# A change to a kernel

A Trainium2 kernel in raw Bass. Each change is traced through the code before it is run; then its result is given, and at the end why.

## The inputs

From the reference program:

~~~python
kernel_name = 'mk_decoder_postln_d1_seqx_r4_9ede7a'
~~~

The reference program's inputs, by name, type and shape:

~~~text
x: float32 [4, 512, 512]
fside_BxS2xS2_0: float32 [4, 512, 512]
ctx_1024: float32 [4, 512, 256]
L0_attn_Wq: float32 [512, 512]
L0_attn_bq: float32 [512]
L0_attn_Wk: float32 [512, 512]
L0_attn_bk: float32 [512]
L0_attn_Wv: float32 [512, 512]
L0_attn_bv: float32 [512]
L0_attn_Wg: float32 [512, 512]
L0_attn_bg: float32 [512]
L0_attn_Wo: float32 [512, 512]
L0_attn_bo: float32 [512]
L0_ffn_gate_w: float32 [8, 512]
L0_ffn_w1: float32 [1408, 512]
L0_ffn_w3: float32 [1408, 512]
L0_ffn_w2: float32 [512, 1408]
L0_ffn_a1: float32 [8, 16, 512]
L0_ffn_b1: float32 [8, 1408, 16]
L0_ffn_a3: float32 [8, 16, 512]
L0_ffn_b3: float32 [8, 1408, 16]
L0_ffn_a2: float32 [8, 16, 1408]
L0_ffn_b2: float32 [8, 512, 16]
~~~

## The kernel

This version passes the check below. Parts that the changes do not touch are left out, as marked.

~~~python
from contextlib import ExitStack
import concourse.bass as bass
from concourse import mybir
F32 = mybir.dt.float32
F32R = mybir.dt.float32r
BF16 = mybir.dt.bfloat16
ALU = mybir.AluOpType
ACT = mybir.ActivationFunctionType
AX = mybir.AxisListType
P = 128
B = 4
T = 512
D = 512
H = 16
DK = D // H
CS = 64
TT = T // P
KT = D // P
GH = P // DK
NG = H // GH
E1 = DK + 1
# ... lines 22 to 29 left out
QT, PQ, PK, PV, AT, PG, OUT = ("qT", "q", "k", "v", "attT", "gate", "out")
MX, MW, RS, SS, XT0, XT1, SW, WT0, WT1 = ("amax_x", "amax_w", "1/s", "s", "xT0", "xT1", "w_scale", "wT0", "wT1")
OX = tuple(f"out{t}" for t in range(TT))
def section(t):
    linear, second = divmod(t, 2)
    half = ((MX, MW), (RS, SS)) if not second else \
        (((XT0, XT1, SW, WT0, WT1), (XT0, SW, WT0))[linear], OX)
    own = [(t, QT), (t + 1, PQ), (t + 1, PK), (t + 1, PV)]
    own += [(linear, item) for item in half[0]]
    own += [(t, AT), (t + 1, PG), (t, OUT)]
    return own + [(linear, item) for item in half[1]]
ORDER = [item for t in range(TT) for item in section(t)]
PER_BANK = len(ORDER) // RING
ATTENTION_ITEMS = (QT, PQ, PK, PV, AT, PG, OUT)
def present(iteration, place):
    t, item = ORDER[place]
    if item not in ATTENTION_ITEMS:
        return 1 <= iteration <= B
    if item in (PQ, PK, PV, PG):
# ... lines 49 to 66 left out
def moments(dve, stats, part, mean, var_eps, wait):
    dve.tensor_tensor(part[:, :, 0:2], stats[:, :, 1:3], stats[:, :, 4:6], ALU.add)
    wait(dve.tensor_tensor(part[:, :, 2], stats[:, :, 1], stats[:, :, 4], ALU.subtract))
    dve.tensor_scalar(mean, part[:, :, 0], 0.5, None, ALU.mult)
    dve.tensor_scalar(part[:, :, 3], part[:, :, 1], 1.0 / D, LN_EPS, ALU.mult, ALU.add)
    wait(dve.scalar_tensor_tensor(part[:, :, 4], part[:, :, 2], 0.25, part[:, :, 2], ALU.mult, ALU.mult))
    return dve.tensor_tensor(var_eps, part[:, :, 3], part[:, :, 4], ALU.add)
def attention_and_experts(nc, xT, x, wT, bias_rows, bias_parts, bias_pick, bo, rope, head_mask, ident_in,
                          w1, w2, x2_dram):
    with ExitStack() as ctx:
        def sb(name, shape, dt=F32):
            return ctx.enter_context(nc.sbuf_tensor(name, shape, dt))
        def sem(name):
            return ctx.enter_context(nc.semaphore(name))
        def sems(name):
            return [sem(name + "1"), sem(name + "2")]
        w_raw = sb("w_raw", [P, KT, D])
        w_hi = sb("w_hi", [P, 5, KT, D], F32R)
        w_lo = sb("w_lo", [P, 5, KT, D], F32R)
# ... lines 86 to 92 left out
        ropes = sb("ropes", [P, 2, TT, DK])
# ... lines 94 to 102 left out
        qk = sb("qk", [P, 2 * D])
        rot_a = sb("rot_a", [P, 2 * D])
        rot_b = sb("rot_b", [P, 2 * D])
        feat = sb("feat", [P, 2 * D])
        v_ext = sb("v_ext", [P, 2, H, E1])
# ... lines 108 to 110 left out
        rden = sb("rden", [P, 2, H])
# ... lines 112 to 119 left out
        rows = sb("rows", [P, 2, D])
        row_max = sb("row_max", [P, 2, TT])
        scale = sb("scale", [P, 2, TT])
        inverse = sb("inverse", [P, 2, TT])
        scaled = [sb("scaled_x", [P, TT, D]), sb("scaled_w", [P, TT, D])]
# ... lines 125 to 130 stand in the diff
        e_part = sb("e_part", [P, TT, 5])
        e_mean = sb("e_mean", [P, TT])
        e_rstd = sb("e_rstd", [P, 3, TT])
        ring = [ctx.enter_context(nc.psum_tensor(f"ring{i}", [P, 512], F32)) for i in range(RING)]
# ... lines 135 to 141 stand in the diff
        bias_ready = sem("bias_ready")
        ones_ready = sem("ones_ready")
        v_ones_ready = sem("v_ones_ready")
        xT_loaded = sems("xT_loaded")
        x_loaded = sem("x_loaded")
# ... lines 147 to 149 left out
        drained = [sem(f"drained{i}") for i in range(RING)]
        rot_a_ready = sem("rot_a_ready")
        rot_b_ready = sem("rot_b_ready")
        rotated = sem("rotated")
        neg_ready = sem("neg_ready")
        exp_ready = sem("exp_ready")
        feat_ready = sem("feat_ready")
# ... lines 157 to 194 left out
        def place(iteration, key):
            n = ORDER.index(key)
            if isinstance(iteration, int):
# ... lines 198 to 201 left out
        def slot(b, t, item):
            if item in (PQ, PK, PV, PG):
                return place(b - 1, (TT, item)) if t == 0 else place(b, (t, item))
            return place(b, (t, item))
        def tile_no(b, t):
            return b * TT + t + 1
        def ahead(b, t, n):
            return b + (t + n) // TT, (t + n) % TT
        def following(b, t):
            return ahead(b, t, 1)
        def exists(b, t):
            return not isinstance(b, int) or tile_no(b, t) <= B * TT
        def has_next(b, t):
            return exists(*following(b, t))
        def has_expert(b):
            return not isinstance(b, int) or b > 0
# ... lines 218 to 222 left out
        def expert_tokens(i, which):
            return (x1, act_in)[which] if i == 0 else w_raw
        block = ctx.enter_context(nc.Block())
        @block.sync
        def _(sp):
            for t in range(2):
# ... lines 229 to 237 stand in the diff
                C = CHANNELS[which]
                if which:
                    sp.wait_ge(scaled_ready[0], 2 * e + 2)
                elif not (isinstance(e, int) and e == 0):
                    sp.wait_ge(scaled_ready[1], 2 * e)
                sp.dma_start(w_raw[:, :, 0:C], (w1, w2)[which][bass.ts(e, D), :]
                             .rearrange("(t p) d -> p t d", p=P)).then_inc(ew_loaded[which], 16)
            def store_x2(e):
                sp.wait_ge(e_normed, (e + 1) * TT)
                sp.dma_start(x2_dram[bass.ts(e, T), :].rearrange("(t p) d -> p t d", p=P),
                             gu[:, :, :]).then_inc(x2_stored, 16)
            def body(b):
# ... lines 250 to 254 left out
                if has_next(b, TT - 1):
                    sp.wait_ge(normed, b * TT + TT)
                    sp.dma_start(x_tok[:, :, :], x[bass.ts(b + 1, T), :]
                                 .rearrange("(t p) d -> p t d", p=P)).then_inc(x_loaded, 16)
            iterations(sp, body)
            load_w(B - 1, 1)
            store_x2(B - 1)
            sp.wait_ge(x2_stored, 16 * B)
        @block.gpsimd
        def _(pool):
            for s in range(2):
                pool.memset(v_ext[:, s, :, DK:E1], 1.0).then_inc(v_ones_ready, 1)
            pool.wait_ge(consts_loaded, CONSTS)
            def split(b, t):
                pool.wait_ge(xhi_ready, tile_no(b, t))
# ... lines 270 to 290 stand in the diff
                pool.tensor_tensor(x_tok[:, t, :], x_tok[:, t, :], bo_bc[:, :], ALU.add).then_inc(xres_ready, 1)
            def diagonals(e, which):
                kc = CHANNELS[which] // P
                pool.wait_ge(s_ready[which], e + 1)
                if isinstance(e, int) and e == 0:
                    pool.wait_ge(consts_loaded, CONSTS)
                for i in range(2):
                    pool.tensor_tensor(diag[:, i, 0:kc, :],
                                       ident[:, :].unsqueeze(1).to_broadcast([P, kc, P]),
                                       small[:, 3 - i, 0:kc].unsqueeze(2).to_broadcast([P, kc, P]),
                                       ALU.mult).then_inc(diag_ready[which], 1)
            def scale_channels(e, which):
                C = CHANNELS[which]
                for i, item in enumerate((RS, SS)):
                    k, _, done, _ = place(e + 1, (which, item))
                    if (which, i) == (0, 0) and not (isinstance(e, int) and e == 0):
                        pool.wait_ge(x2_stored, 16 * e)
                    pool.wait_ge(drained[k], done)
                    pool.tensor_tensor(scaled[i][:, :, 0:C], expert_tokens(i, which)[:, :, 0:C],
                                       rows[:, i, 0:C].unsqueeze(1).to_broadcast([P, TT, C]),
                                       ALU.mult).then_inc(scaled_ready[which], 1)
            def scales_diagonal(e, which):
                pool.wait_ge(scale_ready[which], 2 * e + 2)
                pool.tensor_tensor(diag[:, 0, :, :],
                                   ident[:, :].unsqueeze(1).to_broadcast([P, KT, P]),
                                   scale[:, 1, :].unsqueeze(2).to_broadcast([P, KT, P]),
                                   ALU.mult).then_inc(sw_diag_ready[which], 1)
            def expert_residual(e):
# ... lines 319 to 321 left out
                pool.tensor_tensor(gu[:, :, :], gu[:, :, :], x1[:, :, :], ALU.add).then_inc(summed, 1)
# ... lines 323 to 325 left out
            def body(b):
                for t in range(TT):
# ... lines 328 to 331 left out
                    if has_next(b, t):
                        rotate(*following(b, t))
# ... lines 334 to 347 left out
        def _(act):
            for dst, src in ((bias_part[:, :], bias_parts), (att[:, :], bias_rows),
                             (gate[:, :], bias_pick), (ident[:, :], ident_in), (mask[:, :], head_mask),
                             (ropes[:, :, :, :], rope), (bo_bc[:, :], bo)):
                act.dma_start(dst, src).then_inc(consts_loaded, 16)
            def x_hi(b, t):
                act.wait_ge(xT_loaded[t % 2], 16 * (b * 2 + t // 2 + 1))
                if not (isinstance(b, int) and tile_no(b, t) <= 2):
                    k, _, done, _ = slot(*ahead(b, t, -2), PG)
                    act.wait_ge(filled[k], done)
                act.activation(xT_hi[:, t % 2, :, :], xT_raw[:, t % 2, :, :], ACT.Copy).then_inc(xhi_ready, 1)
            def load_xT(b, t):
                act.wait_ge(xlo_ready, tile_no(b, t) - 2)
                act.dma_start(xT_raw[:, t % 2, :, :], xT[:, bass.ds(b * T + t * P, P)]
                              .rearrange("(k p) t -> p k t", p=P)).then_inc(xT_loaded[t % 2], 16)
# ... lines 363 to 377 stand in the diff
                k, _, done, step = slot(b, t, PV)
                act.wait_ge(filled[k], done)
                act.wait_ge(s_updated, 2 * (tile_no(b, t) - 1))
                if t < 2:
                    act.wait_ge(v_ones_ready, 2)
                act.activation(v_ext[:, t % 2, :, 0:DK], ring[k][:, :].rearrange("p (h e) -> p h e", e=DK),
                               ACT.Copy).then_inc(drained[k], step)
            def gate_out(b, t):
                k, _, done, step = slot(b, t, PG)
                act.wait_ge(filled[k], done)
                if isinstance(b, int) and b == 0 and t == 0:
                    act.wait_ge(bias_ready, 2)
# ... lines 390 to 397 stand in the diff
                act.wait_ge(num_ready, 2 * (tile_no(b, t) - 1))
                act.activation(q_T[:, :, :], ring[k][:, :].rearrange("p (g t) -> p g t", g=NG), ACT.Copy)\
                    .then_inc(drained[k], step)
            def attT_hi(b, t):
                k, _, done, _ = slot(b, t, AT)
                act.wait_ge(filled[k], done)
                if not (isinstance(b, int) and tile_no(b, t) == 1):
                    before = ahead(b, t, -1)
                    k_out, _, done, _ = slot(*before, OUT)
                    act.wait_ge(filled[k_out], done)
                act.activation(att_hi[:, :, :], ring[k][:, :].rearrange("p (g t) -> p g t", g=KT), ACT.Copy)\
# ... lines 409 to 413 left out
            def channel_rows(e, which):
                C = CHANNELS[which]
                for i, item in enumerate((RS, SS)):
                    k, _, done, step = place(e + 1, (which, item))
                    act.wait_ge(filled[k], done)
                    act.activation(rows[:, i, 0:C], ring[k][:, 0:C], ACT.Copy).then_inc(drained[k], step)
            def quantised(e, which, i):
                C = CHANNELS[which]
                act.wait_ge(clamped[which], 2 * e + i + 1)
                act.activation(q[i][:, :, 0:C], scaled[i][:, :, 0:C], ACT.Copy, bias=-ROUND)\
                    .then_inc(q_ready[which], 1)
            def transposed_out(e, which, i):
                for j in range(CHANNELS[which] // P // 2):
                    k, _, done, step = place(e + 1, (which, ((XT0, XT1), (WT0, WT1))[i][j]))
                    act.wait_ge(filled[k], done)
                    act.activation(qT[i][:, 2 * j:2 * j + 2, :],
                                   ring[k][:, :].bitcast(BF16).rearrange("p (c t) -> p c t", c=2),
                                   ACT.Copy).then_inc(drained[k], step)
            def scales_row(e, which):
                k, _, done, step = place(e + 1, (which, SW))
                act.wait_ge(filled[k], done)
                act.activation(rows[:, 0, :], ring[k][:, :], ACT.Copy).then_inc(drained[k], step)
# ... lines 436 to 443 left out
                scales_row(e, which)
                transposed_out(e, which, 1)
            def expert_deviation(e):
                act.wait_ge(e_var_ready, e + 1)
                act.activation(e_rstd[:, 1, :], e_rstd[:, 0, :], ACT.Sqrt).then_inc(e_std_ready, 1)
# ... lines 449 to 459 stand in the diff
                    expert, more = has_expert(b), has_next(b, t)
                    qT_out(b, t)
                    if more:
                        qk_out(*following(b, t), PQ)
                    if expert and t == 2:
                        silu(b - 1)
                    if more:
                        qk_out(*following(b, t), PK)
                        v_out(*following(b, t))
# ... lines 469 to 471 left out
                    if more:
                        gate_out(*following(b, t))
                        exponential(*following(b, t))
# ... lines 475 to 493 left out
        def _(dve):
# ... lines 495 to 502 left out
            dve.tensor_tensor(att[:, :], att[:, :], hi.bitcast(F32), ALU.subtract).then_inc(bias_hi_ready, 1)
            dve.tensor_scalar(feat[:, 0:D], hi.bitcast(F32), bias_part[:, 0:1], None, ALU.mult)\
                .then_inc(bias_hi_ready, 1)
            dve.wait_ge(bias_hi_ready, 3)
            dve.scalar_tensor_tensor(bias_hl[:, :], att[:, :], bias_part[:, 1:2], feat[:, 0:D],
# ... lines 508 to 525 stand in the diff
                dve.wait_ge(num_ready, 2 * (tile_no(b, t) - 1))
                dve.tensor_tensor(s_bd[:, c, :, :].rearrange("p (a g) n -> p a g n", a=2),
                                  s_ps[:, :, 0:2 * GE].rearrange("p a (g n) -> p a g n", g=2),
                                  mask[:, :].unsqueeze(1).unsqueeze(1).to_broadcast([P, 2, 2, GE]),
                                  ALU.mult).then_inc(s_masked, 1)
            def attend(b, t):
                dve.wait_ge(num_ready, 2 * tile_no(b, t))
                n4 = n_ps[:, :, 0:2 * GE].rearrange("p a (h e) -> p a h e", e=E1)
                dve.tensor_scalar(rden[:, 0, :].rearrange("p (a h) -> p a h", a=2), n4[:, :, :, DK],
                                  DEN_EPS, 2.0, ALU.add, ALU.mult).then_inc(den_ready, 1)
                k, _, done, _ = slot(b, t, PG)
                dve.wait_ge(drained[k], done)
                if not (isinstance(b, int) and tile_no(b, t) == 1):
                    before = ahead(b, t, -1)
                    k, _, done, _ = slot(*before, AT)
                    dve.wait_ge(filled[k], done)
                for a in range(2):
                    half = bass.ts(a, D // 2)
                    dve.scalar_tensor_tensor(att[:, half].rearrange("p (h e) -> p h e", e=DK),
                                             gate[:, half].rearrange("p (h e) -> p h e", e=DK), 1.0,
                                             n4[:, a, :, 0:DK], ALU.add, ALU.mult).then_inc(gated, 1)
                dve.wait_ge(den_ready, tile_no(b, t))
                dve.reciprocal(rden[:, 1, :], rden[:, 0, :]).then_inc(rden_ready, 1)
                dve.wait_ge(rden_ready, tile_no(b, t))
                dve.wait_ge(gated, 2 * tile_no(b, t))
                att3 = att[:, :].rearrange("p (h e) -> p h e", e=DK)
                dve.tensor_tensor(att3, att3, rden[:, 1, :].unsqueeze(2).to_broadcast([P, H, DK]), ALU.mult)\
                    .then_inc(att_ready, 1)
            def attT_lo(b, t):
                k, _, _, step = slot(b, t, AT)
                dve.wait_ge(att_hi_ready, tile_no(b, t))
                dve.tensor_tensor(att_lo[:, :, :], ring[k][:, :].rearrange("p (g t) -> p g t", g=KT),
                                  att_hi[:, :, :].bitcast(F32), ALU.subtract).then_inc(drained[k], step)
            def add_residual(b, t):
                k, _, done, step = slot(b, t, OUT)
                dve.wait_ge(filled[k], done)
                dve.wait_ge(xres_ready, tile_no(b, t))
                dve.tensor_tensor(x_tok[:, t, :], ring[k][:, :], x_tok[:, t, :], ALU.add).then_inc(drained[k], step)
# ... lines 564 to 576 left out
            def normalise(b):
# ... lines 578 to 582 left out
                for t in range(TT):
                    dve.tensor_scalar(x1[:, t, :], x_tok[:, t, :], mean[:, t:t + 1], rstd[:, 2, t:t + 1],
                                      ALU.subtract, ALU.mult).then_inc(normed, 1)
# ... lines 586 to 596 left out
            def channel_ratio(e, which):
                C, kc = CHANNELS[which], CHANNELS[which] // P
                link = linked(e, which, 0)
                for i, item in enumerate((MX, MW)):
                    k, _, done, step = place(e + 1, (which, item))
# ... lines 602 to 607 left out
                dve.tensor_tensor(small[:, 1, 0:kc], amax[:, 0, 0:kc], small[:, 0, 0:kc], ALU.mult)\
# ... lines 609 to 615 left out
            def quantise(e, which, i):
                C = CHANNELS[which]
                out = scaled[i]
# ... lines 619 to 622 left out
                dve.tensor_scalar(scale[:, i, :], row_max[:, i, :], Q_EPS, 1.0 / QMAX, ALU.max, ALU.mult)\
# ... lines 624 to 626 left out
                for t in range(TT):
                    dve.tensor_scalar(out[:, t, 0:C], out[:, t, 0:C], inverse[:, i, t:t + 1], ROUND,
                                      ALU.mult, ALU.add).then_inc(shifted[which], 1)
# ... lines 630 to 632 left out
            def linear_out(e, which):
                k, _, done, _ = place(e + 1, (which, SW))
                dve.wait_ge(drained[k], done)
                for t in range(TT):
                    k, _, done, step = place(e + 1, (which, OX[t]))
                    dve.wait_ge(filled[k], done)
                    dve.scalar_tensor_tensor(gu[:, t, :], ring[k][:, :], scale[:, 0, t:t + 1], rows[:, 0, :],
                                             ALU.mult, ALU.mult).then_inc(drained[k], step)
            def activated(e):
                dve.wait_ge(silu_ready, e + 1)
                dve.tensor_tensor(act_in[:, :, :], sl[:, :, 0:D // 2], gu[:, :, D // 2:D], ALU.mult)\
# ... lines 644 to 651 left out
                    .then_inc(e_var_ready, 1)
            def expert_normalise(e):
                dve.wait_ge(e_std_ready, e + 1)
                dve.reciprocal(e_rstd[:, 2, :], e_rstd[:, 1, :]).then_inc(e_rstd_ready, 1)
                dve.wait_ge(e_rstd_ready, e + 1)
# ... lines 657 to 664 stand in the diff
                for t in range(TT):
                    which, second = divmod(t, 2)
                    if expert and not second:
                        if which:
                            activated(b - 1)
                        channel_top(b - 1, which, 0)
                    elif expert:
                        quantise(b - 1, which, 0)
                    mask_state(b, t, 1)
                    if expert and not second:
                        channel_top(b - 1, which, 1)
# ... lines 676 to 689 stand in the diff
                        linear_out(b - 1, which)
                    if has_next(b, t):
                        mask_state(*following(b, t), 0)
                variance(b)
                if expert:
# ... lines 695 to 713 left out
        def _(pe):
            def project(b, t, item):
                k, free, _, step = slot(b, t, item)
                i = (PQ, PK, PV, PG).index(item)
                if item == PQ:
                    pe.wait_ge(xlo_ready, tile_no(b, t))
                pe.wait_ge(drained[k], free)
                pe.matmul(ring[k][:, :], pick[:, i, :], bias_hl[:, :], start=True, stop=False)
                for c in range(KT):
                    last = matmul_split(pe, ring[k][:, :], xT_hi[:, t % 2, c, :], xT_lo[:, t % 2, c, :],
                                        w_hi[:, i, c, :], w_lo[:, i, c, :], False, c == KT - 1)
# ... lines 725 to 731 stand in the diff
                last.then_inc(filled[k], step)
            def update_state(b, t, c):
# ... lines 734 to 739 stand in the diff
                    first = t == 0 and c == 0 and g % 2 == 0
                    last = pe.matmul(s_ps[:, g // 2, (g % 2) * GE:(g % 2 + 1) * GE],
                                     feat[rows_c, D + g * P:D + (g + 1) * P],
                                     v_ext[rows_c, t % 2, g * GH:(g + 1) * GH, :].rearrange("p h e -> p (h e)"),
                                     start=first, stop=True, skip_group_check=True)
                last.then_inc(s_updated, 1)
            def numerators(b, t, c):
                pe.wait_ge(s_masked, 2 * (tile_no(b, t) - 1) + c + 1)
                if c == 0:
                    k, _, done, _ = slot(b, t, QT)
                    pe.wait_ge(drained[k], done)
                    pe.wait_ge(gated, 2 * (tile_no(b, t) - 1))
                    pe.wait_ge(den_ready, tile_no(b, t) - 1)
# ... lines 753 to 757 left out
            def att_transposed(b, t):
                k, free, _, step = slot(b, t, AT)
                pe.wait_ge(att_ready, tile_no(b, t))
                pe.wait_ge(drained[k], free)
                for g in range(NG):
                    last = pe.transpose(ring[k][:, bass.ts(g, P)], att[:, bass.ts(g, P)], ident[:, :])
                last.then_inc(filled[k], step)
            def output(b, t):
                k, free, _, step = slot(b, t, OUT)
                k_at, _, done, _ = slot(b, t, AT)
                pe.wait_ge(drained[k_at], done)
                pe.wait_ge(drained[k], free)
                for c in range(KT):
                    last = matmul_split(pe, ring[k][:, :], att_hi[:, c, :], att_lo[:, c, :],
                                        w_hi[:, 4, c, :], w_lo[:, 4, c, :], c == 0, c == KT - 1)
                last.then_inc(filled[k], step)
            def maxima(e, which):
                for i, item in enumerate((MX, MW)):
                    k, free, _, step = place(e + 1, (which, item))
                    pe.wait_ge(top_ready[which], 2 * e + i + 1)
                    pe.wait_ge(drained[k], free)
                    for c in range(CHANNELS[which] // P):
                        last = pe.transpose(ring[k][:, bass.ts(c, P)], top[:, i, bass.ts(c, P)], ident[:, :])
                    last.then_inc(filled[k], step)
            def channel_rows(e, which):
                C = CHANNELS[which]
                for i, item in enumerate((RS, SS)):
                    k, free, _, step = place(e + 1, (which, item))
# ... lines 786 to 789 left out
            def transposed(e, which, i):
                pe.wait_ge(q_ready[which], 2 * e + i + 1)
                for j in range(CHANNELS[which] // P // 2):
                    k, free, _, step = place(e + 1, (which, ((XT0, XT1), (WT0, WT1))[i][j]))
                    pe.wait_ge(drained[k], free)
                    half = ring[k][:, :].bitcast(BF16).rearrange("p (c t m) -> p c t m", c=2, t=TT)
                    for c in range(2):
                        for t in range(TT):
                            last = pe.transpose(half[:, c, t, :], q[i][:, t, bass.ts(2 * j + c, P)],
# ... lines 799 to 808 left out
            def linear(e, which):
# ... lines 810 to 814 left out
                for t in range(TT):
                    k, free, _, step = place(e + 1, (which, OX[t]))
                    pe.wait_ge(drained[k], free)
                    for c in range(kc):
                        last = pe.matmul(ring[k][:, :], qT[0][:, c, bass.ts(t, P)], qT[1][:, c, :],
# ... lines 820 to 825 left out
            for i, item in enumerate((PQ, PK, PV, PG)):
                pe.wait_ge(w_lo_ready, i + 1)
                project(0, 0, item)
            pe.wait_ge(w_lo_ready, 5)
            def body(b):
                for t in range(TT):
                    which, second = divmod(t, 2)
                    expert, more = has_expert(b), has_next(b, t)
                    q_transposed(b, t)
                    update_state(b, t, 0)
                    if more:
                        project(*following(b, t), PQ)
                    numerators(b, t, 0)
                    update_state(b, t, 1)
                    if more:
                        project(*following(b, t), PK)
                    numerators(b, t, 1)
                    if more:
                        project(*following(b, t), PV)
# ... lines 845 to 847 left out
                    if more:
                        project(*following(b, t), PG)
# ... lines 850 to 864 left out
UP = 2 * D + 2 * P
DOWN = P + D
RAW = 3
FAR = -3.0e38
XC0, U0, UM0, MT, WB0, PREPARED = 0, 4, 8, 12, 13, 15
def mixture(nc, x2_dram, a13g, stream, b2T, ident_in, descending, out_dram):
    with ExitStack() as ctx:
        def sb(name, shape, dt=F32):
            return ctx.enter_context(nc.sbuf_tensor("f_" + name, shape, dt))
        def sem(name):
            return ctx.enter_context(nc.semaphore("f_" + name))
# ... lines 876 to 886 left out
        w_raw = sb("w_raw", [P, RAW, UP + DOWN])
# ... lines 888 to 933 left out
        drained = [sem(f"drained{i}") for i in range(2)]
# ... lines 935 to 939 left out
        exp_ready = sem("exp_ready")
# ... lines 941 to 961 left out
        def slot(b, n):
            return n % 2, b * ((PREPARED + 1 - n % 2) // 2) + n // 2
# ... lines 964 to 974 left out
        def _(sp):
            for dst, src in ((ident[:, :], ident_in), (desc[:, :], descending),
                             (a_raw[:, :, :], a13g.rearrange("(k p) n -> p k n", p=P)), (b2_raw[:, :], b2T)):
                sp.dma_start(dst, src).then_inc(consts_loaded, 16)
            def load_x2(b):
                sp.dma_start(x2[:, :, :], x2_dram[bass.ts(b, T), :].rearrange("(t p) d -> p t d", p=P))\
                    .then_inc(x2_loaded, 16)
            def load_x3(b):
                sp.dma_start(x3[:, :, :], x2_dram[bass.ts(b, T), :].rearrange("(t p) d -> p t d", p=P))\
                    .then_inc(x3_loaded, 16)
            def store(b):
                sp.wait_ge(normed, b * TT + TT)
                sp.dma_start(out_dram[bass.ts(b, T), :].rearrange("(t p) d -> p t d", p=P), x3[:, :, :])\
# ... lines 988 to 990 left out
            with sp.Fori(0, B - 1) as b:
                for n in (XC0 + KT - 2, XC0 + KT - 1):
                    k, before = slot(b, n)
                    sp.wait_ge(filled[k], before + 1)
                load_x2(b + 1)
                store(b)
                sp.wait_ge(out_stored, 16 * b + 16)
                load_x3(b + 1)
            store(B - 1)
            sp.wait_ge(out_stored, 16 * B)
        @block.gpsimd
        def _(pool):
            def gate(b, f, choice):
# ... lines 1004 to 1006 left out
                pool.tensor_tensor(gated[:, choice, :], silu[:, choice, :], weightT[:, choice, :], ALU.mult)\
                    .then_inc(gated_ready, 1)
            def total(b, f):
                pool.wait_ge(act_ready, 2 * tiles(b, f))
                pool.wait_ge(act_lo_ready, 2 * (tiles(b, f) - 1))
                pool.tensor_tensor(act[:, 2, :], act[:, 0, :], act[:, 1, :], ALU.add).then_inc(sum_ready, 1)
            def split_up(b, f):
                pool.wait_ge(up_hi_ready, tiles(b, f))
                pool.tensor_tensor(up_lo[:, f % 2, :], w_raw[:, f % RAW, 0:UP], up_hi[:, f % 2, :].bitcast(F32),
                                   ALU.subtract).then_inc(up_lo_ready, 1)
            def split_down(b, f):
                pool.wait_ge(down_hi_ready, tiles(b, f))
                pool.tensor_tensor(down_lo[:, f % 3, :], w_raw[:, f % RAW, UP:UP + DOWN],
                                   down_hi[:, f % 3, :].bitcast(F32), ALU.subtract).then_inc(down_lo_ready, 1)
            def prepare(b):
# ... lines 1022 to 1025 left out
                for k in range(2):
                    kk, n = slot(b, WB0 + k)
# ... lines 1028 to 1036 left out
            def close(b, following):
                if following:
                    following(b + 1)
            batches(pool, prepare, hidden, close)
        @block.scalar
        def _(sc):
            def fetch(b, f):
# ... lines 1044 to 1046 left out
                sc.dma_start(w_raw[:, f % RAW, :], stream[f, :, :]).then_inc(streamed[f % RAW], 16)
            PER = [len(range(r, FT, RAW)) for r in range(RAW)]
            def split_up(b, f):
# ... lines 1050 to 1052 left out
                sc.activation(up_hi[:, f % 2, :], w_raw[:, r, 0:UP], ACT.Copy).then_inc(up_hi_ready, 1)
            def split_down(b, f):
                r = f % RAW
                sc.wait_ge(z_done, tiles(b, f - 3) if f >= 3 else b * FT)
                sc.activation(down_hi[:, f % 3, :], w_raw[:, r, UP:UP + DOWN], ACT.Copy).then_inc(down_hi_ready, 1)
            sc.wait_ge(consts_loaded, 64)
            sc.activation(a_hi[:, :, :], a_raw[:, :, :], ACT.Copy).then_inc(consts_ready, 1)
            sc.activation(b2_hi[:, :], b2_raw[:, :], ACT.Copy).then_inc(consts_ready, 1)
            def x_hi(b):
                for c in range(KT):
                    k, n = slot(b, XC0 + c)
                    sc.wait_ge(filled[k], n + 1)
                    sc.activation(xT_hi[:, c, :], h_ps[k][:, :], ACT.Copy).then_inc(xT_hi_ready, 1)
# ... lines 1066 to 1070 left out
            def softmax_exp(b):
                sc.wait_ge(gap_ready, b + 1)
                sc.activation(soft[:, 1, :], soft[:, 0, :], ACT.Exp).then_inc(exp_ready, 1)
            def masked_out(b):
                for a in range(4):
                    k, n = slot(b, UM0 + a)
                    sc.wait_ge(filled[k], n + 1)
                    sc.activation(umT_hi[:, a, :], h_ps[k][:, :], ACT.Copy).then_inc(um_hi_ready, 1)
                k, n = slot(b, MT)
                sc.wait_ge(filled[k], n + 1)
                sc.wait_ge(z_masked, 2 * b)
                sc.activation(maskT[:, :, :], h_ps[k][:, :].bitcast(BF16).rearrange("p (a t) -> p a t", a=2),
                              ACT.Copy).then_inc(drained[k], 1)
                for a in range(2):
                    k, n = slot(b, WB0 + a)
                    sc.wait_ge(filled[k], n + 1)
                    sc.activation(weightT[:, a, :], h_ps[k][:, :], ACT.Copy).then_inc(drained[k], 1)
            def z_split(b):
                sc.wait_ge(z_summed, b + 1)
                sc.activation(z_hi[:, :], zm[:, 2, :], ACT.Copy).then_inc(z_hi_ready, 1)
# ... lines 1091 to 1100 left out
            def hidden(b):
                for f in range(FT):
# ... lines 1103 to 1111 left out
                    sc.activation(act_hi[:, 0, :], act[:, 1, :], ACT.Copy).then_inc(act_hi_ready, 1)
                    sc.wait_ge(sum_ready, tiles(b, f))
                    sc.activation(act_hi[:, 1, :], act[:, 2, :], ACT.Copy).then_inc(act_hi_ready, 1)
# ... lines 1115 to 1117 left out
            def close(b, following):
                if following:
# ... lines 1120 to 1125 left out
                if following:
# ... lines 1127 to 1130 left out
        def _(dve):
# ... lines 1132 to 1145 left out
            def x_lo(b):
                for c in range(KT):
                    k, n = slot(b, XC0 + c)
# ... lines 1149 to 1151 left out
            def choose(b):
                link = waiter(step_done, b * 13)
                for t in range(TT):
                    k, n = slot(b, U0 + t)
                    dve.wait_ge(filled[k], n + 1)
                    dve.tensor_copy(ax[:, t, :], h_ps[k][:, 0:NU]).then_inc(drained[k], 1)
                k, n = slot(b, U0 + TT - 1)
# ... lines 1159 to 1179 left out
            def mask(b):
# ... lines 1181 to 1187 left out
                for a in range(2):
                    dve.tensor_copy(masks[:, a, :, :, :],
                                    coef[:, a, :, :].unsqueeze(3).to_broadcast([P, TT, E, R])).then_inc(masks_ready, 1)
                dve.wait_ge(exp_ready, b + 1)
                dve.tensor_scalar(soft[:, 2, :], soft[:, 1, :], 1.0, None, ALU.add).then_inc(weight_ready, 1)
# ... lines 1193 to 1195 left out
                dve.tensor_tensor(weight[:, 1, :], soft[:, 1, :], weight[:, 0, :], ALU.mult).then_inc(weight_ready, 1)
# ... lines 1197 to 1221 left out
            def mask_z(b):
# ... lines 1223 to 1227 left out
                dve.tensor_tensor(zm[:, 2, :], zm[:, 0, :], zm[:, 1, :], ALU.add).then_inc(z_summed, 1)
# ... lines 1229 to 1232 left out
            def normalise(b):
                dve.wait_ge(x3_loaded, 16 * b + 16)
                for t in range(TT):
                    dve.wait_ge(y_ready, b * TT + t + 1)
                    dve.tensor_tensor(x3[:, t, :], y_ps[t][:, :], x3[:, t, :], ALU.add).then_inc(y_added, 1)
# ... lines 1238 to 1244 left out
                for t in range(TT):
                    dve.tensor_scalar(x3[:, t, :], x3[:, t, :], mean[:, t:t + 1], rstd[:, 2, t:t + 1],
                                      ALU.subtract, ALU.mult).then_inc(normed, 1)
# ... lines 1248 to 1258 left out
        def _(pe):
# ... lines 1260 to 1327 left out
            def masked_transposed(b):
# ... lines 1329 to 1338 left out
                half = h_ps[k][:, :].bitcast(BF16).rearrange("p (a t m) -> p a t m", a=2, t=TT)
# ... lines 1340 to 1390 left out
def host_arrays(inputs):
# ... lines 1392 to 1396 left out
    sin, cos = np.sin(ang), np.cos(ang)
# ... lines 1398 to 1420 left out
    return dict(
# ... lines 1422 to 1426 left out
        wT=np.stack([inputs[f"L0_attn_W{c}"].T for c in "qkvgo"]),
# ... lines 1428 to 1443 left out
~~~

## The check

Each version is built for the chip and then run in the instruction-level simulator with its race detector on. The run must end, and the outputs must be finite and agree with the reference within bounds. A version can fail by a data race, a semaphore race, a deadlock, NaN or inf, wrong values, a read of memory that it has not written, or a refusal by the build. The simulator fills memory that was never written with NaN and refuses most reads of bytes that still belong to an earlier tile.

## Change 1, to the kernel above

~~~diff
--- before.py
+++ after.py
@@ -125,6 +125,7 @@
         q = [sb("qx", [P, TT, D], BF16), sb("qw", [P, TT, D], BF16)]
         qT = [sb("qxT", [P, KT, T], BF16), sb("qwT", [P, KT, D], BF16)]
         gu = scaled[0]
+        staging = [w_raw, scaled[0], scaled[1]]
         sl = scaled[1]
         act_in = sb("act_in", [P, TT, D // 2])
         e_stats = stats
@@ -135,7 +136,7 @@
         s_ps = ctx.enter_context(nc.psum_tensor("s_ps", [P, 2, 512], F32))
         n_ps = ctx.enter_context(nc.psum_tensor("n_ps", [P, 2, 512], F32))
         consts_loaded = sem("consts_loaded")
-        w_loaded = sem("w_loaded")
+        w_loaded = [sem(f"w_loaded{i}") for i in range(5)]
         w_hi_ready = sem("w_hi_ready")
         w_lo_ready = sem("w_lo_ready")
         bias_hi_ready = sem("bias_hi_ready")
@@ -229,9 +230,10 @@
                 sp.dma_start(xT_raw[:, t, :, :], xT[:, bass.ts(t, P)]
                              .rearrange("(k p) t -> p k t", p=P)).then_inc(xT_loaded[t], 16)
             for i in range(5):
-                if i:
-                    sp.wait_ge(w_lo_ready, i)
-                sp.dma_start(w_raw[:, :, :], wT[i].rearrange("(k p) n -> p k n", p=P)).then_inc(w_loaded, 16)
+                if i >= 3:
+                    sp.wait_ge(w_lo_ready, i - 2)
+                sp.dma_start(staging[i % 3][:, :, :], wT[i].rearrange("(k p) n -> p k n", p=P))\
+                    .then_inc(w_loaded[i], 16)
             sp.dma_start(x_tok[:, :, :], x[0:T, :].rearrange("(t p) d -> p t d", p=P)).then_inc(x_loaded, 16)
             sp.wait_ge(w_lo_ready, 5)
             def load_w(e, which):
@@ -270,21 +272,22 @@
                 pool.tensor_tensor(xT_lo[:, t % 2, :, :], xT_raw[:, t % 2, :, :],
                                    xT_hi[:, t % 2, :, :].bitcast(F32), ALU.subtract).then_inc(xlo_ready, 1)
             def rotate(b, t):
-                for item in (PQ, PK):
+                sin = ropes[:, 1, t, :].rearrange("p (i two) -> p i two", two=2)
+                for i, item in enumerate((PQ, PK)):
                     k, _, done, _ = slot(b, t, item)
                     pool.wait_ge(drained[k], done)
-                pool.wait_ge(feat_ready, tile_no(b, t) - 1)
-                q4 = qk[:, :].rearrange("p (h i two) -> p h i two", i=DK // 2, two=2)
-                b4 = rot_b[:, :].rearrange("p (h i two) -> p h i two", i=DK // 2, two=2)
-                cos = ropes[:, 0, t, :].unsqueeze(1).to_broadcast([P, 2 * H, DK])
-                sin = ropes[:, 1, t, :].rearrange("p (i two) -> p i two", two=2)
-                pool.tensor_tensor(rot_a[:, :].rearrange("p (h i) -> p h i", i=DK),
-                                   qk[:, :].rearrange("p (h i) -> p h i", i=DK), cos, ALU.mult)\
-                    .then_inc(rot_a_ready, 1)
-                for two in range(2):
-                    pool.tensor_tensor(b4[:, :, :, two], q4[:, :, :, 1 - two],
-                                       sin[:, :, two].unsqueeze(1).to_broadcast([P, 2 * H, DK // 2]),
-                                       ALU.mult).then_inc(rot_b_ready, 1)
+                    pool.wait_ge(feat_ready, 2 * (tile_no(b, t) - 1) + i)
+                    q4 = qk[:, bass.ts(i, D)].rearrange("p (h i two) -> p h i two", i=DK // 2, two=2)
+                    b4 = rot_b[:, bass.ts(i, D)].rearrange("p (h i two) -> p h i two", i=DK // 2, two=2)
+                    for two in range(2):
+                        pool.tensor_tensor(b4[:, :, :, two], q4[:, :, :, 1 - two],
+                                           sin[:, :, two].unsqueeze(1).to_broadcast([P, H, DK // 2]),
+                                           ALU.mult).then_inc(rot_b_ready, 1)
+                    if i == 0:
+                        pool.tensor_tensor(rot_a[:, 0:D].rearrange("p (h i) -> p h i", i=DK),
+                                           qk[:, 0:D].rearrange("p (h i) -> p h i", i=DK),
+                                           ropes[:, 0, t, :].unsqueeze(1).to_broadcast([P, H, DK]), ALU.mult)\
+                            .then_inc(rot_a_ready, 1)
             def residual(b, t):
                 if t == 0:
                     pool.wait_ge(x_loaded, b * 16 + 16)
@@ -363,15 +366,15 @@
             for t in range(2):
                 x_hi(0, t)
             load_xT(0, 2)
-            for i in range(5):
-                act.wait_ge(w_loaded, 16 * (i + 1))
-                act.activation(w_hi[:, i, :, :], w_raw[:, :, :], ACT.Copy).then_inc(w_hi_ready, 1)
+            def weight_hi(i):
+                act.wait_ge(w_loaded[i], 16)
+                act.activation(w_hi[:, i, :, :], staging[i % 3][:, :, :], ACT.Copy).then_inc(w_hi_ready, 1)
             def qk_out(b, t, item):
                 k, _, done, step = slot(b, t, item)
                 act.wait_ge(filled[k], done)
-                if item == PQ:
-                    act.wait_ge(rot_a_ready, tile_no(b, t) - 1)
-                    act.wait_ge(rot_b_ready, 2 * (tile_no(b, t) - 1))
+                if not (isinstance(b, int) and tile_no(b, t) == 1):
+                    act.wait_ge(rot_b_ready, 4 * (tile_no(b, t) - 1) - (2 if item == PQ else 0))
+                    act.wait_ge(rot_a_ready, 2 * (tile_no(b, t) - 1) - (1 if item == PQ else 0))
                 act.activation(qk[:, bass.ts((PQ, PK).index(item), D)], ring[k][:, :], ACT.Copy)\
                     .then_inc(drained[k], step)
             def v_out(b, t):
@@ -390,8 +393,10 @@
                 act.wait_ge(gated, 2 * (tile_no(b, t) - 1))
                 act.activation(gate[:, :], ring[k][:, :], ACT.Tanh, scale=0.5).then_inc(drained[k], step)
             def exponential(b, t):
-                act.wait_ge(neg_ready, tile_no(b, t))
-                act.activation(rot_b[:, :], rot_b[:, :], ACT.Exp).then_inc(exp_ready, 1)
+                for i in range(2):
+                    act.wait_ge(neg_ready, 2 * (tile_no(b, t) - 1) + i + 1)
+                    half = bass.ts(i, D)
+                    act.activation(rot_b[:, half], rot_b[:, half], ACT.Exp).then_inc(exp_ready, 1)
             def qT_out(b, t):
                 k, _, done, step = slot(b, t, QT)
                 act.wait_ge(filled[k], done)
@@ -449,11 +454,15 @@
             def deviation(b):
                 act.wait_ge(var_ready, b + 1)
                 act.activation(rstd[:, 1, :], rstd[:, 0, :], ACT.Sqrt).then_inc(std_ready, 1)
+            for i in range(3):
+                weight_hi(i)
             qk_out(0, 0, PQ)
             qk_out(0, 0, PK)
+            weight_hi(3)
             v_out(0, 0)
+            weight_hi(4)
+            exponential(0, 0)
             gate_out(0, 0)
-            exponential(0, 0)
             def body(b):
                 for t in range(TT):
                     which, second = divmod(t, 2)
@@ -508,18 +517,28 @@
                                      ALU.mult, ALU.add).then_inc(bias_ready, 1)
             for i in range(5):
                 dve.wait_ge(w_hi_ready, i + 1)
-                dve.tensor_tensor(w_lo[:, i, :, :], w_raw[:, :, :], w_hi[:, i, :, :].bitcast(F32),
+                dve.tensor_tensor(w_lo[:, i, :, :], staging[i % 3][:, :, :], w_hi[:, i, :, :].bitcast(F32),
                                   ALU.subtract).then_inc(w_lo_ready, 1)
-            def rotated_sum(b, t):
-                dve.wait_ge(rot_a_ready, tile_no(b, t))
-                dve.wait_ge(rot_b_ready, 2 * tile_no(b, t))
-                dve.tensor_tensor(rot_a[:, :], rot_a[:, :], rot_b[:, :], ALU.add).then_inc(rotated, 1)
-                dve.wait_ge(rotated, tile_no(b, t))
-                dve.tensor_scalar(rot_b[:, :], rot_a[:, :], 0.0, None, ALU.min).then_inc(neg_ready, 1)
-            def features(b, t):
-                dve.wait_ge(exp_ready, tile_no(b, t))
+            def rotated_sum(b, t, i):
+                half = bass.ts(i, D)
+                n = 2 * (tile_no(b, t) - 1) + i + 1
+                dve.wait_ge(rot_b_ready, 2 * n)
+                if i:
+                    k, _, done, _ = slot(b, t, PK)
+                    dve.wait_ge(drained[k], done)
+                    dve.tensor_tensor(rot_a[:, half].rearrange("p (h i) -> p h i", i=DK),
+                                      qk[:, half].rearrange("p (h i) -> p h i", i=DK),
+                                      ropes[:, 0, t, :].unsqueeze(1).to_broadcast([P, H, DK]), ALU.mult)\
+                        .then_inc(rot_a_ready, 1)
+                dve.wait_ge(rot_a_ready, n)
+                dve.tensor_tensor(rot_a[:, half], rot_a[:, half], rot_b[:, half], ALU.add).then_inc(rotated, 1)
+                dve.wait_ge(rotated, n)
+                dve.tensor_scalar(rot_b[:, half], rot_a[:, half], 0.0, None, ALU.min).then_inc(neg_ready, 1)
+            def features(b, t, i):
+                half = bass.ts(i, D)
+                dve.wait_ge(exp_ready, 2 * (tile_no(b, t) - 1) + i + 1)
                 dve.wait_ge(s_updated, 2 * (tile_no(b, t) - 1))
-                dve.scalar_tensor_tensor(feat[:, :], rot_a[:, :], 0.0, rot_b[:, :], ALU.max, ALU.add)\
+                dve.scalar_tensor_tensor(feat[:, half], rot_a[:, half], 0.0, rot_b[:, half], ALU.max, ALU.add)\
                     .then_inc(feat_ready, 1)
             def mask_state(b, t, c):
                 dve.wait_ge(s_updated, 2 * (tile_no(b, t) - 1) + c + 1)
@@ -657,8 +676,10 @@
                 for t in range(TT):
                     dve.tensor_scalar(gu[:, t, :], gu[:, t, :], e_mean[:, t:t + 1], e_rstd[:, 2, t:t + 1],
                                       ALU.subtract, ALU.mult).then_inc(e_normed, 1)
-            rotated_sum(0, 0)
-            features(0, 0)
+            for i in range(2):
+                rotated_sum(0, 0, i)
+            for i in range(2):
+                features(0, 0, i)
             mask_state(0, 0, 0)
             def body(b):
                 expert = has_expert(b)
@@ -676,14 +697,17 @@
                     elif expert:
                         quantise(b - 1, which, 1)
                     attend(b, t)
+                    if has_next(b, t):
+                        rotated_sum(*following(b, t), 0)
                     attT_lo(b, t)
                     if has_next(b, t):
-                        rotated_sum(*following(b, t))
+                        rotated_sum(*following(b, t), 1)
                     if expert and not second:
                         channel_ratio(b - 1, which)
                     add_residual(b, t)
                     if has_next(b, t):
-                        features(*following(b, t))
+                        features(*following(b, t), 0)
+                        features(*following(b, t), 1)
                     if expert and not second:
                         channel_scale(b - 1, which)
                     elif expert:
@@ -725,7 +749,7 @@
                 last.then_inc(filled[k], step)
             def q_transposed(b, t):
                 k, free, _, step = slot(b, t, QT)
-                pe.wait_ge(feat_ready, tile_no(b, t))
+                pe.wait_ge(feat_ready, 2 * tile_no(b, t) - 1)
                 pe.wait_ge(drained[k], free)
                 for g in range(NG):
                     last = pe.transpose(ring[k][:, bass.ts(g, P)], feat[:, bass.ts(g, P)], ident[:, :])
@@ -734,6 +758,7 @@
                 if c == 0:
                     k, _, done, _ = slot(b, t, PV)
                     pe.wait_ge(drained[k], done)
+                    pe.wait_ge(feat_ready, 2 * tile_no(b, t))
                 pe.wait_ge(s_masked, 2 * (tile_no(b, t) - 1) + c)
                 rows_c = slice(c * CS, (c + 1) * CS)
                 for g in range(NG):
~~~

### Trace

1. Hunks in order.
 - `staging = [w_raw, scaled[0], scaled[1]]`: a new list over three buffers of [P, 4, 512] fp32.
 - `w_loaded`: one semaphore becomes five.
 - SP weight loads: target `staging[i % 3]`, wait `w_lo_ready >= i - 2` only from i = 3.
 - Pool `rotate`: split into halves i = 0 (PQ) and i = 1 (PK); touches `qk`, `rot_a`, `rot_b`, `ropes`, `feat_ready`, `rot_a_ready`, `rot_b_ready`. The cosine product of half 1 leaves Pool.
 - ACT: the weight loop becomes `weight_hi(i)`; `qk_out` gets per-half waits.
 - ACT `exponential`: two halves, `neg_ready`, `exp_ready`.
 - ACT prologue: `weight_hi` is interleaved, and `exponential(0, 0)` precedes `gate_out(0, 0)`.
 - DVE: `w_lo` reads `staging`; `rotated_sum` and `features` take a half, and half 1's cosine product moves here.
 - DVE prologue and body: new call order.
 - PE: `q_transposed` waits `2 * tile_no - 1`; `update_state` at c = 0 waits `2 * tile_no`.

2. Staging. DMAs 0, 1, 2 go to `w_raw`, `scaled[0]`, `scaled[1]` with no wait. Does DMA 3 overwrite `w_raw` too early? It waits `w_lo_ready >= 1`, which DVE raises after `w_lo` 0, itself behind `w_hi_ready >= 1`; both readers of `w_raw` are finished. DMA 4 waits 2 and reuses `scaled[0]` by the same chain. The shapes agree, since KT = TT = 4. The later `load_w` sits behind `sp.wait_ge(w_lo_ready, 5)`.

3. `w_loaded[i]` receives one increment of 16 and `weight_hi(i)` waits 16 on it. The Trainium skill's DMA page warns that two DMAs in flight on one semaphore can fill each other's count; five separate semaphores avoid that here.

4. Can the interleaved ACT prologue starve the weights? ACT does `weight_hi` 0 to 2, and DVE follows to `w_lo_ready` 3. PE's `project(0, 0, PQ)` needs 1 and PK needs 2, so both `qk_out` calls are reachable. `weight_hi(3)` needs DMA 3, which needs `w_lo_ready` 1, already met. `v_out` needs PV, projected after 3. `weight_hi(4)` needs DMA 4, which needs 2. DVE then reaches `w_lo_ready` 5. Nothing blocks up to here.

5. ACT next stands at `exponential(0, 0)`, i = 0, waiting `neg_ready >= 1`. This is raised by `rotated_sum(0, 0, 0)` on DVE. There n = 2 * 0 + 0 + 1 = 1, so DVE waits `rot_b_ready >= 2` and `rot_a_ready >= 1`.

6. Pool at tile (0, 0), i = 0: `slot(0, 0, PQ)` is drained by `qk_out(0, 0, PQ)`. The next line is `pool.wait_ge(feat_ready, 2 * (tile_no(b, t) - 1) + i)`. With `tile_no` = 0 * 4 + 0 + 1 = 1, the threshold is 0 and passes. Two `rot_b` products raise `rot_b_ready` to 2, and the `rot_a` product raises `rot_a_ready` to 1. DVE's half 0 therefore runs and `neg_ready` becomes 1; ACT does the first exponential, and `exp_ready` becomes 1.

7. Pool at i = 1: PK is drained, and the threshold is 2 * (1 - 1) + 1 = 1. Who raises `feat_ready` to 1? The printed increment is in `features`: `.then_inc(feat_ready, 1)`. Its first execution is `features(0, 0, 0)`, for this same tile. The question is whether DVE can reach it without Pool's half 1.

8. The DVE prologue reads `for i in range(2): rotated_sum(0, 0, i)` and only then `for i in range(2): features(0, 0, i)`. DVE therefore stands in `rotated_sum(0, 0, 1)` before any `features`. There n = 2 and the first wait is `dve.wait_ge(rot_b_ready, 2 * n)`, that is `rot_b_ready >= 4`. The count is 2. The other two increments are the i = 1 products on Pool, which stand behind the `feat_ready >= 1` wait in Pool's own stream.

9. The cycle is closed: Pool waits for `features(0, 0, 0)`, and that follows on DVE a wait for Pool's half 1. Could another engine break it? ACT is in `exponential(0, 0)` at i = 1, waiting `neg_ready >= 2`, which comes from the same blocked `rotated_sum(0, 0, 1)`. PE projects PG and then waits in `q_transposed` for `feat_ready >= 1`. SP and ACT raise neither `feat_ready` nor `rot_b_ready` in any printed line, and waits on one engine's stream are taken in order. No schedule avoids it.

10. Is the threshold right for some other tile? For tile n it is 2(n - 1) + 1. The features before tile n total 2(n - 1), so the extra one is always tile n's own half 0. In the body, `rotated_sum(..., 1)` also precedes `features(..., 0)`, so every tile has the same cycle. The overwritten bytes, half 1 of `rot_b`, needed only the previous tile's 2(n - 1) features. The wait is one tile-half too late rather than too early. Pool's call of `rotate(0, 0)` lies in left-out lines; without it half 0 and half 1 would have no producer for the first tile, so DVE would hang anyway.

11. The remaining places, briefly. `qk_out` for PQ of tile n waits `rot_b_ready >= 4(n - 1) - 2` and `rot_a_ready >= 2(n - 1) - 1`, which are the previous tile's half 0 reads. PK waits the full counts, which include DVE's cosine product through `rot_a_ready`. Both `rot_a_ready` increments are ordered, Pool's before DVE's: DVE's half 1 follows its half 0 wait on Pool's. `q_transposed` at `2 * tile_no - 1` reads only q columns of `feat`, written by half 0, and `update_state` waits for both halves. The new DVE product reads `qk` after `drained` of PK, and all its operands are in SBUF at the same start partition. These places show no fault.

12. Weighing: one fault was found, and it is certain on every schedule and met in the prologue before any output is written. Weight staging, counts and operands hold as far as the printed lines go. The forecast is a hang on tile (0, 0): Pool at `feat_ready >= 1`, DVE at `rot_b_ready >= 4`, ACT at `neg_ready >= 2`, PE at `feat_ready >= 1`.

Verdict before the run: it deadlocks (chance of passing: 2 in 100).

### Result

The version deadlocked.

~~~text
DeadlockException: Deadlock detected!
simulate(): machine quiescent with 9 timeline(s) still parked — deadlock:
  Core 0: DVE waits for PL, PL waits for DVE.
  The program has branches, so an instruction said to be still to come may never run.
  Core 0: DVE is stuck at I-1080 (EventSemaphore, just before kernel.py:529): rot_b_ready (Sem126) is 2 and must be >= 4. PL I-144 (TensorTensor, kernel.py:283) would add 1, but PL is stuck at it; 45 more instructions would add to it.
  Core 0: PL is stuck at I-144 (TensorTensor, kernel.py:283): feat_ready (Sem130) is 0 and must be >= 1. DVE I-1088 (TensorScalarPtr, kernel.py:541) would add 1, but comes 5 instructions after I-1080, where DVE is stuck; 23 more instructions would add to it.
  Core 0: SP is stuck at I-65 (DMACopy, kernel.py:259): normed (Sem145) is 0 and must be >= 4. DVE I-1274 (TensorScalarPtr, kernel.py:603) would add 1, but comes 122 instructions after I-1080, where DVE is stuck; 11 more instructions would add to it.
  Core 0: PE is stuck at I-2244 (EventSemaphore, just before kernel.py:755): feat_ready (Sem130) is 0 and must be >= 1. DVE I-1088 (TensorScalarPtr, kernel.py:541) would add 1, but comes 5 instructions after I-1080, where DVE is stuck; 23 more instructions would add to it.
  Core 0: ACT is stuck at I-457 (Activation, kernel.py:399): neg_ready (Sem128) is 1 and must be >
~~~

## Trying a fix

Steps 7 to 10 found this: Pool's `feat_ready` 0 against 1 and DVE's `rot_b_ready` 2 against 4 are its cycle; SP, PE and ACT wait behind DVE. The threshold must count only earlier tiles' features: `2 * (tile_no(b, t) - 1)`, never negative.

~~~diff
--- before.py
+++ after.py
@@ -277,5 +277,5 @@
                     k, _, done, _ = slot(b, t, item)
                     pool.wait_ge(drained[k], done)
-                    pool.wait_ge(feat_ready, 2 * (tile_no(b, t) - 1) + i)
+                    pool.wait_ge(feat_ready, 2 * (tile_no(b, t) - 1))
                     q4 = qk[:, bass.ts(i, D)].rearrange("p (h i two) -> p h i two", i=DK // 2, two=2)
                     b4 = rot_b[:, bass.ts(i, D)].rearrange("p (h i two) -> p h i two", i=DK // 2, two=2)
~~~

For the first tile both Pool waits become 0, so DVE gets its four `rot_b_ready` increments. Later tiles wait for both features of the previous tile, the last readers of `rot_b` and of Pool's half of `rot_a`. The next `feat_ready` increment follows Pool's half 1 products, so it cannot race these waits. The remaining risk is a fault beyond the prologue that the hang hid, likely in how the halves meet left-out lines; the printed counts agree. Chance of passing: 88 in 100.

The patched version passed the check.

The run confirms that the prologue no longer hangs and that no second fault shows in the simulator; the patched version was not run on a chip. The patch cures the fault and keeps both halves of the change. Half 0 still waits for the previous tile's second `features`, one increment more than its own bytes need, as in the failing version, so that overlap is given up. The other hunks were not tested alone.

## Why change 1 failed

A reuse wait may count only increments whose producers do not themselves wait for the work behind it. The rule follows because each engine takes its waits in order. Before the change, `pool.wait_ge(feat_ready, tile_no(b, t) - 1)` counted whole earlier tiles and protected `rot_a` and `rot_b`.

A chip would hang as well (not run); the Trainium skill's hang page names an unsatisfiable set of semaphore waits as a cause.

The trace in hindsight. The forecast of the trace holds. Steps 7 and 8 decided it, and the values at which step 12 parks Pool, DVE and PE match the message.

Step 10 is loose, though its conclusion that DVE would hang stands, in "without it half 0 and half 1 would have no producer": DVE's `rotated_sum` itself produces half 1's cosine product when `if i:` holds; only half 0's `rot_a` and both halves' `rot_b` products come from Pool. Its "one tile-half too late" agrees with the repaired count 2(n - 1) for half 1.

The call of `rotate(0, 0)` rested on left-out lines; the message, with Pool stuck there, settles it. The pass of the patched version supports steps 2 to 4 and 11 in the simulator.

To carry over. When a stage is split into parts, count for each reuse wait the increments that the earlier tiles alone supply. If the wait counts one more, check that its producer does not stand, on its own engine or through another, behind the part that waits.
